# Last block's final four units accumulated as two column halves in separate PSUM banks, with a reworked kernel ending across the tensor, scalar and vector engines

A Trainium2 kernel in raw Bass, reviewed for correctness before it was run.

## The reference

~~~python
import numpy as np
import jax
import jax.numpy as jnp
def _softmax(x, axis=-1):
    return jax.nn.softmax(x, axis=axis)
def _gelu(x):
    return jax.nn.gelu(x, approximate=True)
def _silu(x):
    return jax.nn.silu(x)
def _sigmoid(x):
    return jax.nn.sigmoid(x)
def _layernorm(x, axis=-1, eps=1e-05):
    m = jnp.mean(x, axis=axis, keepdims=True)
    v = jnp.var(x, axis=axis, keepdims=True)
    return (x - m) / jnp.sqrt(v + eps)
def _scatter_add(tgt, idx, src, axis=0):
    return tgt.at[idx].add(src)
def _segment_sum(src, seg, n):
    return jax.ops.segment_sum(src, seg, n)
kernel_name = 'mk_adj_resnorm_d1_adj_r2_64b2d9'
def setup_inputs(seed: int=0):
    np.random.seed(seed)
    _w = jnp.asarray
    def _rec_inputs():
        import jax
        import jax.numpy as jnp
        _gk = jax.random.key(seed)
        x = -0.0002928 + 1 * jax.random.normal(jax.random.fold_in(_gk, 1), (8192, 256), jnp.float32)
        _a = jax.random.bernoulli(jax.random.fold_in(_gk, 2), 0.000244141, (8192, 8192))
        _a = jnp.logical_or(_a, jnp.eye(8192, dtype=bool))
        _af = _a.astype(jnp.float32)
        _af = _af * jax.random.uniform(jax.random.fold_in(_gk, 3), (8192, 8192), jnp.float32, 0.05, 1)
        adj = _af
        return (x, adj)
    x, adj = _rec_inputs()
    def _L0_gnn_setup():
        import jax, jax.numpy as jnp
        import numpy as np
        def _bin_sign(v):
            return jnp.sign(v)
        def _bin_sign_z(v):
            return jnp.maximum(jnp.sign(v), 0.0)
        key = jax.random.key(seed)
        k1, k2, k3 = jax.random.split(key, 3)
        N, D_IN, D_OUT = (4096, 256, 256)
        x = jax.random.normal(k1, (N, D_IN), dtype=jnp.float32)
        support = jax.random.uniform(k2, (N, N), dtype=jnp.float32)
        weight = jax.random.normal(k3, (D_OUT, D_IN), dtype=jnp.float32)
        return {'x': x, 'support': support, 'weight': weight}
    _L0_gnn_all = _L0_gnn_setup()
    _L0_gnn_in = {k: v for k, v in _L0_gnn_all.items() if k in ('weight',)}
    del _L0_gnn_all
    return {'x': x, 'adj': adj, 'L0_gnn_weight': _L0_gnn_in['weight']}
def reference(x, adj, L0_gnn_weight):
    import jax
    import jax.numpy as jnp
    def _L0_gnn_ref(x, support, weight):
        import jax, jax.numpy as jnp
        import numpy as np
        def _bin_sign(v):
            return jnp.sign(v)
        def _bin_sign_z(v):
            return jnp.maximum(jnp.sign(v), 0.0)
        bw = _bin_sign(weight)
        ba = _bin_sign_z(x)
        xw = ba @ bw.T
        out = support @ xw
        return jax.nn.relu(out)
    x = _layernorm(x + _L0_gnn_ref(x, adj, L0_gnn_weight), axis=-1)
    return x
_drawn_inputs = setup_inputs
def setup_inputs(seed=0):
    import zlib
    import numpy as np
    out = dict(_drawn_inputs(seed))
    spreads = {}
    factors = {}
    for name, (base, spread) in spreads.items():
        noise = np.random.default_rng([zlib.crc32(name.encode()), seed]).standard_normal(out[name].shape)
        drawn = base * np.exp(spread * noise) if base else spread * noise
        out[name] = jnp.asarray(drawn.astype(out[name].dtype))
    for name, factor in factors.items():
        out[name] = (out[name] * factor).astype(out[name].dtype)
    return out
~~~

## The kernel before

This version passed the check below.

~~~python
import concourse.bass as bass
from concourse import mybir
from contextlib import ExitStack
P = 128
Q = 32
G = P // Q
BANK = 512
def build(nc, x, adj, w, out):
    f32, f32r, bf16 = mybir.dt.float32, mybir.dt.float32r, mybir.dt.bfloat16
    ALU = mybir.AluOpType
    ACT = mybir.ActivationFunctionType
    N, D = x.shape
    MB = BANK
    NT = MB // Q
    MT = MB // P
    NBLK = N // MB
    DH = D // P
    SLOTS = 4
    CH = 8
    KC = N // CH
    KG = KC // G
    KB = KG // Q
    NCHUNK = NBLK * CH
    UK = 2
    UE = UK * MB
    UPC = KB // UK
    UB = CH * UPC
    UNITS = NBLK * UB
    RING = 6
    V_UNITS = 10
    TP = 4
    EPS = 1e-5
    GK = 4
    GROUPS = CH * KB // GK
    UPG = GK // UK
    STEP_BUFS = 2
    BACK_AT = 4
    PIECES = [(NBLK - 1, range(0, MT // 2)), (NBLK, range(MT // 2, MT))]
    kinds = ["V" if n * V_UNITS % UB < V_UNITS else "P" for n in range(UB)] * NBLK
    before = {k: [0] * (UNITS + 1) for k in "PV"}
    for n, kind in enumerate(kinds):
        for k in "PV":
            before[k][n + 1] = before[k][n] + (k == kind)
    assert "VV" not in "".join(kinds) and kinds[-1] == "P"
    def ordinal(n):
        return before[kinds[n]][n]
    X_PIECES = [(0, GK), (GK, GK)] + [(c * KB, KB) for c in range(1, CH)]
    def piece_of_group(g):
        return g if g < KB // GK else g * GK // KB + 1
    adj_v = adj.rearrange("(b t i) (c g k) -> b c g i t k", t=NT, i=Q, c=CH, g=G)
    x_turn = x.rearrange("(c g b j) d -> c g j b d", c=CH, g=G, b=KB)
    x_rows = x.rearrange("(b m p) d -> b p m d", m=MT, p=P)
    out_rows = out.rearrange("(b m p) d -> b p m d", m=MT, p=P)
    w_rows = w.rearrange("(a p) i -> p a i", p=P)
    ctx = ExitStack()
    with ctx:
        def sb(name, shape, dt):
            return ctx.enter_context(nc.sbuf_tensor(name, shape, dt))
        def sem(name):
            return ctx.enter_context(nc.semaphore(name))
        with nc.sbuf_tensor("x_sb", [P, CH * KB, D], f32) as x_sb:
            pass
        xw = sb("xw", [P, CH * KB, D], f32r)
        raw = sb("raw", [P, SLOTS, NT * KG], f32)
        turned = sb("turned", [P, TP, UE], f32)
        hi = sb("hi", [P, RING, UE], f32r)
        lo = sb("lo", [P, RING, UE], f32r)
        rows = sb("rows", [P, MT, D], f32)
        relu = sb("relu", [P, DH, MB], f32)
        ident = sb("ident", [P, P], f32)
        ident_b = sb("ident_b", [P, P], bf16)
        stats = sb("stats", [P, MT, 6], f32)
        mv = sb("mv", [P, MT, 2], f32)
        std = sb("std", [P, MT], f32)
        rstd = sb("rstd", [P, MT], f32)
        shift = sb("shift", [P, MT], f32)
        eps = sb("eps", [P, 1], f32)
        warm = sb("warm", [P, 1], f32)
        flat = [t.rearrange("p a b -> p (a b)") for t in (relu[:], rows[:])]
        step_x = flat[0].bitcast(bf16).rearrange("p (s k d) -> p s k d", s=STEP_BUFS, k=GK)
        step_xT = flat[1].bitcast(bf16).rearrange("p (s k a n) -> p s k a n", s=2, k=GK, a=DH)
        w_sb, w_neg = (flat[1][:, i * DH * D:(i + 1) * DH * D].rearrange("p (a i) -> p a i", a=DH) for i in range(2))
        sign_w = sb("sign_w", [P, DH, D], bf16)
        sign_wT = sb("sign_wT", [P, DH, D], bf16)
        ps = ctx.enter_context(nc.psum_tensor("ps", [P, 8 * BANK], f32))
        acc = [[ps[:, (2 * h + a) * BANK:(2 * h + a + 1) * BANK] for a in range(DH)] for h in range(2)]
        back = ps[:, 6 * BANK:8 * BANK].rearrange("p (m d) -> p m d", m=MT)
        turned_v = ps[:, 4 * BANK:6 * BANK]
        ps_xw = ps[:, 2 * BANK:4 * BANK].rearrange("p (k d) -> p k d", k=GK)
        ps_xT = [ps[:, b * BANK:(b + 1) * BANK].bitcast(bf16).rearrange("p (k a n) -> p k a n", k=GK, a=DH)
                 for b in (6, 7)]
        ps_wT = ps[:, 4 * BANK:5 * BANK].bitcast(bf16)[:, 0:DH * D].rearrange("p (a d) -> p a d", a=DH)
        w_loaded = sem("w_loaded")
        x_loaded = [sem(f"x_loaded{i}") for i in range(len(X_PIECES))]
        halves_loaded = [sem(f"halves_loaded{i}") for i in range(2)]
        adj_loaded = [sem(f"adj_loaded{s}") for s in range(SLOTS)]
        rows_loaded = sem("rows_loaded")
        rows_stored = sem("rows_stored")
        zeroed = sem("zeroed")
        eps_set = sem("eps_set")
        idents_made = sem("idents_made")
        w_negs = sem("w_negs")
        signs_made = sem("signs_made")
        signs_turned = sem("signs_turned")
        signs_copied = sem("signs_copied")
        steps_made = sem("steps_made")
        steps_turned = sem("steps_turned")
        steps_copied = sem("steps_copied")
        xw_made = sem("xw_made")
        xw_copied = sem("xw_copied")
        units_turned = sem("units_turned")
        his_made = sem("his_made")
        p_los_made = sem("p_los_made")
        v_los_made = sem("v_los_made")
        units_used = sem("units_used")
        first_halves = sem("first_halves")
        relus_made = sem("relus_made")
        relus_turned = sem("relus_turned")
        sums_made = sem("sums_made")
        stats_made = sem("stats_made")
        mvs_made = sem("mvs_made")
        stds_made = sem("stds_made")
        rstds_made = sem("rstds_made")
        shifts_made = sem("shifts_made")
        blocks_done = sem("blocks_done")
        last_piece_done = sem("last_piece_done")
        block = ctx.enter_context(nc.Block())
        LOWER, UPPER = range(0, G // 2), range(G // 2, G)
        def raw_view(ch):
            return raw[:, ch % SLOTS, :].rearrange("p (t k) -> p t k", t=NT)
        def start_chunk(eng, ch, quadrants):
            for g in quadrants:
                eng.dma_start(raw_view(ch)[g * Q:(g + 1) * Q],
                              adj_v[ch // CH, ch % CH, g]).then_inc(adj_loaded[ch % SLOTS], 16)
        def start_half(eng, i, quadrants):
            k0, k1 = i * KG // 2, (i + 1) * KG // 2
            for g in quadrants:
                eng.dma_start(raw_view(0)[g * Q:(g + 1) * Q, :, k0:k1],
                              adj_v[0, 0, g, :, :, k0:k1]).then_inc(halves_loaded[i], 16)
        def start_x(eng, i, quadrants):
            first, count = X_PIECES[i]
            c, k = first // KB, first % KB
            for g in quadrants:
                eng.dma_start(x_sb[g * Q:(g + 1) * Q, first:first + count],
                              x_turn[c, g, :, k:k + count]).then_inc(x_loaded[i], 16)
        def issue_at(ch, half):
            early = 4 + 2 * half if ch < CH else max(CH + 3 - ch, 0) + half
            return max(UPC * (ch - SLOTS + 1) + early, 0)
        def x_at(c, half):
            return max(UPC * c - 9 + 2 * half, 0)
        @block.sync
        def _(sp):
            sp.dma_start(w_sb, w_rows).then_inc(w_loaded, 16)
            for i in range(2):
                start_x(sp, i, LOWER)
                start_half(sp, i, LOWER)
            def load_chunk(ch):
                if ch >= SLOTS:
                    sp.wait_ge(units_turned, (ch - SLOTS + 1) * UPC)
                start_chunk(sp, ch, LOWER)
            def store_rows(b):
                sp.wait_ge(blocks_done, b + 1)
                sp.dma_start(out_rows[b], rows[:]).then_inc(rows_stored, 16)
            def load_rows(b):
                if b == 0:
                    sp.wait_ge(xw_made, GROUPS)
                else:
                    sp.wait_ge(rows_stored, b * 16)
                sp.dma_start(rows[:], x_rows[b]).then_inc(rows_loaded, 16)
            start_x(sp, 2, LOWER)
            load_chunk(1)
            for c in range(2, CH):
                for half in range(2):
                    sp.wait_ge(units_turned, x_at(c, half) + 1)
                    start_x(sp, c + 1, LOWER[half:half + 1])
                    sp.wait_ge(units_turned, issue_at(c, half) + 1)
                    start_chunk(sp, c, LOWER[half:half + 1])
            for b in range(1, NBLK):
                for c in range(CH):
                    load_chunk(b * CH + c)
                    if c == 2 and b >= 2:
                        store_rows(b - 2)
                    if c == 3:
                        load_rows(b - 1)
            store_rows(NBLK - 2)
            load_rows(NBLK - 1)
            for b, ms in PIECES:
                if b == NBLK - 1:
                    sp.wait_ge(blocks_done, NBLK)
                else:
                    sp.wait_ge(last_piece_done, 1)
                sp.dma_start(out_rows[NBLK - 1, :, ms[0]:ms[-1] + 1],
                             rows[:, ms[0]:ms[-1] + 1]).then_inc(rows_stored, 16)
            sp.wait_ge(rows_stored, (NBLK - 1 + len(PIECES)) * 16)
        @block.gpsimd
        def _(pool):
            pool.memset(eps[:], EPS).then_inc(eps_set, 1)
            pool.memset(ident[:], 0.0).then_inc(zeroed, 1)
            pool.memset(ident_b[:], 0.0).then_inc(zeroed, 1)
            pool.wait_ge(zeroed, 2)
            for m in (ident, ident_b):
                pool.affine_select(out=m[:], in_=m[:], compare_op=ALU.not_equal, fill=1.0, base=0,
                                   pattern=[[-1, P]], channel_multiplier=1).then_inc(idents_made, 1)
            for n in range(UNITS):
                if kinds[n] == "P":
                    pool.wait_ge(his_made, n + 1)
                    pool.tensor_tensor(lo[:, n % RING], turned[:, ordinal(n) % TP], hi[:, n % RING].bitcast(f32),
                                       ALU.subtract).then_inc(p_los_made, 1)
        @block.scalar
        def _(act):
            def copy_step(n):
                act.wait_ge(steps_turned, n + 1)
                if n >= 2:
                    act.wait_ge(xw_made, n - 1)
                act.activation(step_xT[:, n % 2], ps_xT[n % 2], ACT.Copy).then_inc(steps_copied, 1)
            def copy_xw(n):
                act.wait_ge(xw_made, n + 1)
                act.activation(xw[:, n * GK:(n + 1) * GK], ps_xw, ACT.Copy).then_inc(xw_copied, 1)
            def make_hi(n):
                act.wait_ge(units_turned, n + 1)
                if n >= RING:
                    act.wait_ge(units_used, n - RING + 1)
                src = turned[:, ordinal(n) % TP] if kinds[n] == "P" else turned_v
                act.activation(hi[:, n % RING], src, ACT.Copy).then_inc(his_made, 1)
            def make_relu(b):
                act.wait_ge(first_halves, b + 1)
                if b:
                    act.wait_ge(relus_turned, b * MT)
                for a in range(DH):
                    if a == 1:
                        act.wait_ge(units_used, (b + 1) * UB)
                    act.activation(relu[:, a], acc[b % 2][a], ACT.Relu).then_inc(relus_made, 1)
            def make_std(n, ms):
                act.wait_ge(mvs_made, n + 1)
                act.activation(std[:, ms], mv[:, ms, 1], ACT.Sqrt, bias=eps[:]).then_inc(stds_made, 1)
            def normalise(n, m, last):
                act.wait_ge(shifts_made, n + 1)
                done = act.activation(rows[:, m], rows[:, m], ACT.Identity,
                                      bias=shift[:, m:m + 1], scale=rstd[:, m:m + 1])
                if last:
                    done.then_inc(blocks_done, 1)
            def ending(b, u):
                if u == RING - 1:
                    make_relu(b)
                if u == 18:
                    make_std(b, slice(0, MT))
                if 22 <= u < 22 + MT:
                    normalise(b, u - 22, u - 22 == MT - 1)
            act.wait_ge(eps_set, 1)
            act.activation(warm[:], eps[:], ACT.Copy)
            for i in range(2):
                start_x(act, i, UPPER)
                start_half(act, i, UPPER)
            start_x(act, 2, UPPER)
            start_chunk(act, 1, UPPER)
            for n in range(UNITS):
                make_hi(n)
                if n == 0:
                    copy_step(1)
                for c in range(2, CH):
                    for half in range(2):
                        if n == x_at(c, half):
                            start_x(act, c + 1, UPPER[half:half + 1])
                for ch in range(2, NCHUNK):
                    for half in range(2):
                        if n == issue_at(ch, half):
                            start_chunk(act, ch, UPPER[half:half + 1])
                if n < UB:
                    g = n // UPG
                    if n % UPG and g >= 1:
                        copy_xw(g)
                    if n % UPG and 1 <= g < GROUPS - 1:
                        copy_step(g + 1)
                else:
                    ending(n // UB - 1, n % UB)
            make_relu(NBLK - 1)
            for n, ms in PIECES:
                make_std(n, slice(ms[0], ms[-1] + 1))
            n, ms = PIECES[0]
            for m in ms:
                normalise(n, m, m == ms[-1])
        @block.vector
        def _(dve):
            dve.wait_ge(w_loaded, 16)
            dve.tensor_scalar(w_neg, w_sb, 0.0, None, ALU.is_lt).then_inc(w_negs, 1)
            dve.wait_ge(w_negs, 1)
            dve.scalar_tensor_tensor(out=sign_w[:], in0=w_sb, scalar=0.0, in1=w_neg,
                                     op0=ALU.is_gt, op1=ALU.subtract).then_inc(signs_made, 1)
            def make_step(n):
                dve.wait_ge(x_loaded[piece_of_group(n)], G * 16)
                if n >= STEP_BUFS:
                    dve.wait_ge(steps_turned, n - STEP_BUFS + 1)
                dve.tensor_scalar(step_x[:, n % STEP_BUFS], x_sb[:, n * GK:(n + 1) * GK], 0.0, None,
                                  ALU.is_gt).then_inc(steps_made, 1)
            def turn(n):
                ch, u = n // UPC, n % UPC
                if ch == 0:
                    if u % 2 == 0:
                        dve.wait_ge(halves_loaded[u // 2], G * 16)
                elif u == 0:
                    dve.wait_ge(adj_loaded[ch % SLOTS], (ch // SLOTS + (ch % SLOTS > 0)) * G * 16)
                if kinds[n] == "P":
                    dst = turned[:, ordinal(n) % TP]
                    if ordinal(n) >= TP:
                        dve.wait_ge(p_los_made, ordinal(n) - TP + 1)
                else:
                    dst = turned_v
                    if n == 0:
                        dve.wait_ge(signs_copied, 1)
                    else:
                        dve.wait_ge(v_los_made, ordinal(n))
                src = raw[:, ch % SLOTS, :].rearrange("p (t k j) -> p k t j", t=NT, j=Q)[:, u * UK:(u + 1) * UK]
                dve.transpose(dst.rearrange("p (k t j) -> p k t j", k=UK, j=Q), src).then_inc(units_turned, 1)
            def make_lo(n):
                dve.wait_ge(his_made, n + 1)
                dve.tensor_tensor(lo[:, n % RING], turned_v[:, :],
                                  hi[:, n % RING].bitcast(f32), ALU.subtract).then_inc(v_los_made, 1)
            def add_rows(ms):
                dve.tensor_tensor(rows[:, ms], back[:, ms], rows[:, ms], ALU.add).then_inc(sums_made, 1)
            def make_stats(n, m):
                dve.wait_ge(sums_made, n + 1)
                dve.bn_stats(stats[:, m], rows[:, m]).then_inc(stats_made, 1)
            def make_mv(m):
                return dve.bn_aggr(mv[:, m], stats[:, m])
            def make_rstd(n, ms):
                dve.wait_ge(stds_made, n + 1)
                dve.reciprocal(rstd[:, ms], std[:, ms]).then_inc(rstds_made, 1)
            def make_shift(n, ms):
                dve.wait_ge(rstds_made, n + 1)
                dve.scalar_tensor_tensor(out=shift[:, ms], in0=mv[:, ms, 0], scalar=-1.0, in1=rstd[:, ms],
                                         op0=ALU.mult, op1=ALU.mult).then_inc(shifts_made, 1)
            def ending(b, u):
                whole = slice(0, MT)
                if u == 13:
                    dve.wait_ge(relus_turned, (b + 1) * MT)
                    dve.wait_ge(rows_loaded, (b + 1) * 16)
                    add_rows(whole)
                if u == 14:
                    for m in range(MT):
                        make_stats(b, m)
                if u == 15:
                    dve.wait_ge(stats_made, (b + 1) * MT)
                if u == 16:
                    for m in range(MT):
                        last = make_mv(m)
                    last.then_inc(mvs_made, 1)
                if u == 20:
                    make_rstd(b, whole)
                if u == 21:
                    make_shift(b, whole)
            make_step(0)
            dve.wait_ge(signs_turned, 1)
            dve.tensor_copy(sign_wT[:], ps_wT).then_inc(signs_copied, 1)
            dve.wait_ge(steps_turned, 1)
            dve.tensor_copy(step_xT[:, 0], ps_xT[0]).then_inc(steps_copied, 1)
            dve.wait_ge(xw_made, 1)
            dve.tensor_copy(xw[:, 0:GK], ps_xw).then_inc(xw_copied, 1)
            for n in range(UNITS):
                turn(n)
                if n == 0:
                    make_step(1)
                if n and kinds[n - 1] == "V":
                    make_lo(n - 1)
                c = n // UPC + 1
                if n % UPC == UPC - 1 and c < CH:
                    for g in range(c * KB // GK, (c + 1) * KB // GK):
                        make_step(g)
                if n >= UB:
                    ending(n // UB - 1, n % UB)
            dve.wait_ge(rows_loaded, NBLK * 16)
            for n, ms in PIECES:
                dve.wait_ge(relus_turned, (NBLK - 1) * MT + ms[-1] + 1)
                add_rows(slice(ms[0], ms[-1] + 1))
                for m in ms:
                    make_stats(n, m)
                dve.wait_ge(stats_made, (NBLK - 1) * MT + ms[-1] + 1)
                for m in ms:
                    last = make_mv(m)
                last.then_inc(mvs_made, 1)
            n, ms = PIECES[0]
            make_rstd(n, slice(ms[0], ms[-1] + 1))
            make_shift(n, slice(ms[0], ms[-1] + 1))
            n, ms = PIECES[1]
            make_rstd(n, slice(ms[0], ms[-1] + 1))
            dve.wait_ge(rstds_made, n + 1)
            for m in ms:
                last = dve.tensor_scalar(rows[:, m], rows[:, m], mv[:, m, 0:1], rstd[:, m:m + 1],
                                         ALU.subtract, ALU.mult)
            last.then_inc(last_piece_done, 1)
        @block.tensor
        def _(pe):
            pe.wait_ge(idents_made, 2)
            pe.wait_ge(signs_made, 1)
            for a in range(DH):
                for i in range(DH):
                    last = pe.transpose(ps_wT[:, i, a * P:(a + 1) * P], sign_w[:, a, i * P:(i + 1) * P], ident_b[:])
            last.then_inc(signs_turned, 1)
            def turn_step(n):
                pe.wait_ge(steps_made, n + 1)
                if n >= 2:
                    pe.wait_ge(steps_copied, n - 1)
                for k in range(GK):
                    for i in range(DH):
                        last = pe.transpose(ps_xT[n % 2][:, k, i], step_x[:, n % STEP_BUFS, k, i * P:(i + 1) * P],
                                            ident_b[:])
                last.then_inc(steps_turned, 1)
            def make_xw(n):
                pe.wait_ge(steps_copied, n + 1)
                if n >= 1:
                    pe.wait_ge(xw_copied, n)
                for k in range(GK):
                    for i in range(DH):
                        last = pe.matmul(ps_xw[:, k], step_xT[:, n % 2, k, i], sign_wT[:, i],
                                         start=(i == 0), stop=(i == DH - 1))
                last.then_inc(xw_made, 1)
            def use_unit(n):
                b, u = n // UB, n % UB
                if b == 0 and u % UPG == 0:
                    pe.wait_ge(xw_copied, u // UPG + 1)
                if u == 0 and b >= 2:
                    pe.wait_ge(relus_made, (b - 1) * DH)
                pe.wait_ge(p_los_made if kinds[n] == "P" else v_los_made, ordinal(n) + 1)
                def product(k, a, part):
                    step = u * UK + k
                    return pe.matmul(acc[b % 2][a], xw[:, step, a * P:(a + 1) * P],
                                     part[:, n % RING, k * MB:(k + 1) * MB],
                                     start=(step == 0 and part is hi), stop=(step == CH * KB - 1 and part is lo))
                if u == UB - 1:
                    for a in range(DH):
                        for k in range(UK):
                            for part in (hi, lo):
                                last = product(k, a, part)
                        if a == 0:
                            last.then_inc(first_halves, 1)
                else:
                    for k in range(UK):
                        for a in range(DH):
                            for part in (hi, lo):
                                last = product(k, a, part)
                last.then_inc(units_used, 1)
            def turn_back(b):
                if b:
                    pe.wait_ge(sums_made, b)
                for a in range(DH):
                    pe.wait_ge(relus_made, b * DH + a + 1)
                    for m in range(MT):
                        last = pe.transpose(back[:, m, a * P:(a + 1) * P], relu[:, a, m * P:(m + 1) * P],
                                            ident[:])
                        if a == DH - 1:
                            last.then_inc(relus_turned, 1)
            turn_step(0)
            pe.wait_ge(signs_copied, 1)
            make_xw(0)
            turn_step(1)
            for n in range(UNITS):
                use_unit(n)
                if n < UB and n % UPG == 0:
                    g = n // UPG
                    if g + 1 < GROUPS:
                        make_xw(g + 1)
                    if g + 2 < GROUPS:
                        turn_step(g + 2)
                if n >= UB and n % UB == BACK_AT:
                    turn_back(n // UB - 1)
            turn_back(NBLK - 1)
_INS = ['x', 'adj', 'L0_gnn_weight']
_OUTS = [((8192, 256), 'float32')]
def kernel(**inputs):
    import numpy as _np
    import concourse.bacc as _bacc
    from concourse import mybir as _mybir
    from concourse.bass_utils import run_bass_kernel_spmd as _run
    nc = _bacc.Bacc("TRN2", target_bir_lowering=False, num_devices=1)
    arrays, args = {}, []
    for name in _INS:
        a = _np.ascontiguousarray(inputs[name])
        arrays[f"in_{name}_dram"] = a
        args.append(nc.dram_tensor(f"in_{name}_dram", a.shape, _mybir.dt.from_np(a.dtype), kind="ExternalInput").ap())
    for i, (shape, dtype) in enumerate(_OUTS):
        dt = _mybir.dt.from_np(_np.dtype(dtype))
        args.append(nc.dram_tensor(f"out_{i}_dram", shape, dt, kind="ExternalOutput").ap())
    build(nc, *args)
    r = _run(nc, [arrays], core_ids=[0])
    got = tuple(r.results[0][f"out_{i}_dram"] for i in range(len(_OUTS)))
    return got[0]
~~~

## The change

The change shortens what runs after the last matmul. For the last block the main accumulation stops four units early, and ScalarE copies it to SBUF while TensorE works through those four units in two 256-column halves held in free PSUM banks. VectorE adds each half's tail to the copied main sum. TensorE turns the first half back while the second half's tail is still running, and the ReLU is folded into the residual add, so the first output piece is normalised and stored earlier.

~~~diff
--- before.py
+++ after.py
@@ -34,8 +34,10 @@
     GROUPS = CH * KB // GK
     UPG = GK // UK
     STEP_BUFS = 2
     BACK_AT = 4
+    TAIL = 4
+    HALF = MB // 2
     PIECES = [(NBLK - 1, range(0, MT // 2)), (NBLK, range(MT // 2, MT))]
     kinds = ["V" if n * V_UNITS % UB < V_UNITS else "P" for n in range(UB)] * NBLK
     before = {k: [0] * (UNITS + 1) for k in "PV"}
     for n, kind in enumerate(kinds):
@@ -85,8 +87,9 @@
         ps = ctx.enter_context(nc.psum_tensor("ps", [P, 8 * BANK], f32))
         acc = [[ps[:, (2 * h + a) * BANK:(2 * h + a + 1) * BANK] for a in range(DH)] for h in range(2)]
         back = ps[:, 6 * BANK:8 * BANK].rearrange("p (m d) -> p m d", m=MT)
         turned_v = ps[:, 4 * BANK:6 * BANK]
+        tail = [[ps[:, b * BANK:b * BANK + HALF] for b in banks] for banks in ((0, 1), (4, 5))]
         ps_xw = ps[:, 2 * BANK:4 * BANK].rearrange("p (k d) -> p k d", k=GK)
         ps_xT = [ps[:, b * BANK:(b + 1) * BANK].bitcast(bf16).rearrange("p (k a n) -> p k a n", k=GK, a=DH)
                  for b in (6, 7)]
         ps_wT = ps[:, 4 * BANK:5 * BANK].bitcast(bf16)[:, 0:DH * D].rearrange("p (a d) -> p a d", a=DH)
@@ -113,8 +116,11 @@
         p_los_made = sem("p_los_made")
         v_los_made = sem("v_los_made")
         units_used = sem("units_used")
         first_halves = sem("first_halves")
+        tail_sums = sem("tail_sums")
+        mains_copied = sem("mains_copied")
+        sums_joined = sem("sums_joined")
         relus_made = sem("relus_made")
         relus_turned = sem("relus_turned")
         sums_made = sem("sums_made")
         stats_made = sem("stats_made")
@@ -272,14 +278,18 @@
                     if n % UPG and 1 <= g < GROUPS - 1:
                         copy_step(g + 1)
                 else:
                     ending(n // UB - 1, n % UB)
-            make_relu(NBLK - 1)
-            for n, ms in PIECES:
-                make_std(n, slice(ms[0], ms[-1] + 1))
+            act.wait_ge(relus_turned, (NBLK - 1) * MT)
+            act.wait_ge(units_used, UNITS - TAIL)
+            for a in range(DH):
+                act.activation(relu[:, a], acc[(NBLK - 1) % 2][a], ACT.Copy).then_inc(mains_copied, 1)
             n, ms = PIECES[0]
+            make_std(n, slice(ms[0], ms[-1] + 1))
             for m in ms:
                 normalise(n, m, m == ms[-1])
+            n, ms = PIECES[1]
+            make_std(n, slice(ms[0], ms[-1] + 1))
         @block.vector
         def _(dve):
             dve.wait_ge(w_loaded, 16)
             dve.tensor_scalar(w_neg, w_sb, 0.0, None, ALU.is_lt).then_inc(w_negs, 1)
@@ -367,21 +377,36 @@
                         make_step(g)
                 if n >= UB:
                     ending(n // UB - 1, n % UB)
             dve.wait_ge(rows_loaded, NBLK * 16)
-            for n, ms in PIECES:
-                dve.wait_ge(relus_turned, (NBLK - 1) * MT + ms[-1] + 1)
-                add_rows(slice(ms[0], ms[-1] + 1))
+            def count(n, ms):
                 for m in ms:
                     make_stats(n, m)
                 dve.wait_ge(stats_made, (NBLK - 1) * MT + ms[-1] + 1)
                 for m in ms:
                     last = make_mv(m)
                 last.then_inc(mvs_made, 1)
+            def join(i, a):
+                half = slice(i * HALF, (i + 1) * HALF)
+                dve.wait_ge(mains_copied, a + 1)
+                dve.wait_ge(tail_sums, i * DH + a + 1)
+                dve.tensor_tensor(relu[:, a, half], tail[i][a], relu[:, a, half], ALU.add).then_inc(sums_joined, 1)
+            def add_piece(n, ms):
+                dve.wait_ge(relus_turned, (NBLK - 1) * MT + ms[-1] + 1)
+                piece = slice(ms[0], ms[-1] + 1)
+                dve.scalar_tensor_tensor(out=rows[:, piece], in0=back[:, piece], scalar=0.0, in1=rows[:, piece],
+                                         op0=ALU.max, op1=ALU.add).then_inc(sums_made, 1)
+                count(n, ms)
+            join(0, 0)
+            join(0, 1)
             n, ms = PIECES[0]
+            add_piece(n, ms)
+            join(1, 0)
+            join(1, 1)
             make_rstd(n, slice(ms[0], ms[-1] + 1))
             make_shift(n, slice(ms[0], ms[-1] + 1))
             n, ms = PIECES[1]
+            add_piece(n, ms)
             make_rstd(n, slice(ms[0], ms[-1] + 1))
             dve.wait_ge(rstds_made, n + 1)
             for m in ms:
                 last = dve.tensor_scalar(rows[:, m], rows[:, m], mv[:, m, 0:1], rstd[:, m:m + 1],
@@ -419,13 +444,15 @@
                     pe.wait_ge(xw_copied, u // UPG + 1)
                 if u == 0 and b >= 2:
                     pe.wait_ge(relus_made, (b - 1) * DH)
                 pe.wait_ge(p_los_made if kinds[n] == "P" else v_los_made, ordinal(n) + 1)
+                last_step = CH * KB - 1 - (TAIL * UK if b == NBLK - 1 else 0)
                 def product(k, a, part):
                     step = u * UK + k
                     return pe.matmul(acc[b % 2][a], xw[:, step, a * P:(a + 1) * P],
                                      part[:, n % RING, k * MB:(k + 1) * MB],
-                                     start=(step == 0 and part is hi), stop=(step == CH * KB - 1 and part is lo))
+                                     start=(step == 0 and part is hi),
+                                     stop=(step == last_step and part is lo))
                 if u == UB - 1:
                     for a in range(DH):
                         for k in range(UK):
                             for part in (hi, lo):
@@ -437,8 +464,44 @@
                         for a in range(DH):
                             for part in (hi, lo):
                                 last = product(k, a, part)
                 last.then_inc(units_used, 1)
+            def use_tail():
+                for i in range(2):
+                    n0 = i * HALF
+                    for n in range(UNITS - TAIL, UNITS):
+                        if i == 0:
+                            pe.wait_ge(p_los_made if kinds[n] == "P" else v_los_made, ordinal(n) + 1)
+                        if i == 1 and n == UNITS - TAIL:
+                            pe.wait_ge(v_los_made, ordinal(UNITS - 3) + 1)
+                        def product(k, a, part):
+                            step = n % UB * UK + k
+                            return pe.matmul(tail[i][a], xw[:, step, a * P:(a + 1) * P],
+                                             part[:, n % RING, k * MB + n0:k * MB + n0 + HALF],
+                                             start=(n == UNITS - TAIL and k == 0 and part is hi),
+                                             stop=(step == CH * KB - 1 and part is lo))
+                        if n < UNITS - 1:
+                            for k in range(UK):
+                                for a in range(DH):
+                                    for part in (hi, lo):
+                                        product(k, a, part)
+                        else:
+                            for a in range(DH):
+                                for k in range(UK):
+                                    for part in (hi, lo):
+                                        last = product(k, a, part)
+                                last.then_inc(tail_sums, 1)
+                        if i == 1 and n == UNITS - TAIL + 1:
+                            turn_piece(0)
+                turn_piece(1)
+            def turn_piece(i):
+                for a in range(DH):
+                    pe.wait_ge(sums_joined, i * DH + a + 1)
+                    for m in PIECES[i][1]:
+                        last = pe.transpose(back[:, m, a * P:(a + 1) * P], relu[:, a, m * P:(m + 1) * P],
+                                            ident[:])
+                        if a == DH - 1:
+                            last.then_inc(relus_turned, 1)
             def turn_back(b):
                 if b:
                     pe.wait_ge(sums_made, b)
                 for a in range(DH):
@@ -451,9 +514,9 @@
             turn_step(0)
             pe.wait_ge(signs_copied, 1)
             make_xw(0)
             turn_step(1)
-            for n in range(UNITS):
+            for n in range(UNITS - TAIL):
                 use_unit(n)
                 if n < UB and n % UPG == 0:
                     g = n // UPG
                     if g + 1 < GROUPS:
@@ -461,9 +524,11 @@
                     if g + 2 < GROUPS:
                         turn_step(g + 2)
                 if n >= UB and n % UB == BACK_AT:
                     turn_back(n // UB - 1)
-            turn_back(NBLK - 1)
+            pe.wait_ge(sums_made, NBLK - 1)
+            pe.wait_ge(relus_made, (NBLK - 1) * DH)
+            use_tail()
 _INS = ['x', 'adj', 'L0_gnn_weight']
 _OUTS = [((8192, 256), 'float32')]
 def kernel(**inputs):
     import numpy as _np
~~~

## The check

The check is the build for the chip, then a run in the instruction-level simulator with its race detector on. The run must end, and the outputs must be finite and agree with the reference within bounds. The ways it can end:

A. it passes
B. a data race: two accesses to the same memory (SBUF, PSUM or DRAM) that nothing orders, a PSUM bank conflict among them
C. a semaphore race: a wait that different increments can meet, or an increment or clear that is not ordered with a wait and can change what the wait sees
D. deadlock or hang: instructions wait on each other for ever, whether the build finds the cycle, the simulator stops, or the run times out
E. NaN or inf turns up in an output or on the way
F. wrong values: finite, but they differ from the reference by more than the check allows
G. a read of memory that was never written or still holds another tile's data, or an access out of bounds
H. the build refuses the kernel: no space, an operand or instruction that the hardware rules do not allow, or a check of the builder such as low-precision accumulation
I. the chip stops the program with an error

## The review, before the run

Sizes: `UNITS`=512, `UB`=32, `NBLK`=16, `MT`=4, `DH`=2, `RING`=6. The tail is units 508 to 511, whose kinds are P, V, P, P (28·10%32=24, 29→2, 30→12, 31→22).

**PSUM banks (the place that deserves the least trust).**
- Block 15 accumulates in banks 2 and 3. `tail[0]` is in banks 0 and 1, which held block 14. ScalarE's last read of them is `make_relu(14)`, and `pe.wait_ge(relus_made, (NBLK - 1) * DH)` is 30, exactly what 15 calls give.
- `tail[1]` is in banks 4 and 5, which are `turned_v`. The last V unit is 509, with ordinal 159. PE waits for `v_los_made` 160. `make_lo(509)` runs at n=510, after waiting on `his_made` 510, so both the ScalarE and the VectorE read are closed. Units 510 and 511 are P and go through SBUF `turned`.
- `back` piece 0 is bank 6 and piece 1 is bank 7. PE waits `sums_made` 15 before either. While VectorE reads bank 6, PE writes only banks 4 and 5.
- The mains copy reads banks 2 and 3, which PE no longer writes after unit 507.
- `join(i,0)` reads bank 0 or 4 while PE may still finish bank 1 or 5. `tail_sums` rises after each `a`, so no bank is shared.

**Accumulation flags.**
- The main group stops at step 55 (63−8), which is unit 27, the last one given to `use_unit`.
- Each tail bank gets `start` once, at unit 508, k=0, hi, and `stop` at step 63, lo.
- All four tail groups have their own bank, so no `start` clears another group's bits. The transposes placed between them go to bank 6.

**Semaphore counts.**
- `units_used` reaches 508. ScalarE waits 508, and `make_hi(511)` needs only 506.
- `first_halves` reaches 15, and the wait for 16 is gone with `make_relu(15)`.
- `relus_turned` goes 60, then 62, then 64. VectorE waits 62 and 64.
- `tail_sums` reaches 4, `mains_copied` 2 and `sums_joined` 4, matching the waits.
- `stats_made` waits are 62 and 64. `mvs_made` and `stds_made` are 16 and 17. `blocks_done` reaches 16.
- Each of these semaphores is raised by one engine, in order.

**Deadlock.**
- PE stops at `turn_piece(0)` until `join(0,1)`. That join needs `tail_sums` 2, already given, and the ScalarE copies, which need only unit 507 and block 14's transposes.
- VectorE's `add_piece(15)` needs `turn_piece(0)`. `join(1,*)` then needs units 510 and 511, which PE runs next without waiting.
- VectorE's `make_rstd(15)` needs `make_std(15)`, which ScalarE issues straight after the copies. ScalarE's second `make_std` comes after `normalise`, whose `make_shift(15)` VectorE issues before `add_piece(16)`. There is no cycle.

**Buffers in flight.**
- Tail slots in `hi` and `lo` are 4, 5, 0 and 1. No later unit overwrites them, so the second pass is safe.
- `relu` is rewritten only after `relus_turned` 60. `join(1,*)` writes columns 256–511 after `relus_turned` 62, when PE has read 0–255, and PE reads each `a` of them only after its `sums_joined`.
- ScalarE normalises `rows[:, 0:2]` while VectorE writes `rows[:, 2:4]`. `mv`, `std` and `rstd` are split by the same columns.
- Block 14's readers of `rows` and `rstd` are closed by `rows_loaded` 256, which follows `blocks_done` 15 and the store.
- VectorE reads after its own writes are held by `sums_made`, `stats_made` and `rstds_made`.

**Layout and numerics.**
- A unit's columns are (k, t, i), so `k * MB + n0` with width 256 selects block rows 0–255 or 256–511. These are m=0,1 and m=2,3, matching `PIECES`.
- `relu` now holds signed sums. The transpose carries them, and `op0=ALU.max` against 0.0 followed by `add` gives relu plus x.
- Splitting the fp32 sum only changes rounding.

**Operands.** Each new VectorE instruction takes one PSUM tensor and one SBUF tensor, all fp32. This meets the Trainium skill's "PSUM — Partial Sum Buffer" limit of one PSUM tensor input. The matmuls are 256 wide, inside one bank.

Chances: A 91, B 3, C 1, D 1, E 0.5, F 1.5, G 0.5, H 1, I 0.5.

Forecast: A

## The result

The version passed the check. It also gave the right result on a Trainium2 chip.

## An earlier try

An earlier version of this change failed with a data race:

~~~text
PsumBankConflict: PSUM bank conflict (core 0): Activation READ(ps) and the earlier PE WRITE(ps) both use PSUM bank 2, partitions 0-31, and nothing orders them: the earlier instruction is PE instruction #4477 and engine Activation is only synchronized with PE instructions through #4472. Two engines may not access one 2048-byte PSUM bank within the same 32-partition quadrant at the same time, reads included and whether or not their bytes overlap (here partitions 0-127 on PE and 0-127 on Activation): the bank is one single-ported RAM per partition and the hardware does not arbitrate. On trn2 the NEFF runs to completion and NRT reports TRAINIUM_NC_ERROR_TYPE_PSUM_COLLISION (NRT_EXEC_COMPLETED_WITH_ERR, code 1004), a colliding read can return corrupted data and a colliding Activation or DVE write is mostly dropped; measured for every pairing of a PE write, an Activation read or write and a DVE read or write in one block, clean across quadrants and across banks. Order the two with a semaphore wait, or put them on different banks. (neuron-cc's scheduler fences such pairs, in a pass concourse does not run; Tile serializes the accesses to each PSUM bank.)
[cut]
~~~

From that version to this one:

~~~diff
--- before.py
+++ after.py
@@ -36,6 +36,7 @@
     STEP_BUFS = 2
     BACK_AT = 4
     TAIL = 4
+    HALF = MB // 2
     PIECES = [(NBLK - 1, range(0, MT // 2)), (NBLK, range(MT // 2, MT))]
     kinds = ["V" if n * V_UNITS % UB < V_UNITS else "P" for n in range(UB)] * NBLK
     before = {k: [0] * (UNITS + 1) for k in "PV"}
@@ -87,6 +88,7 @@
         acc = [[ps[:, (2 * h + a) * BANK:(2 * h + a + 1) * BANK] for a in range(DH)] for h in range(2)]
         back = ps[:, 6 * BANK:8 * BANK].rearrange("p (m d) -> p m d", m=MT)
         turned_v = ps[:, 4 * BANK:6 * BANK]
+        tail = [[ps[:, b * BANK:b * BANK + HALF] for b in banks] for banks in ((0, 1), (4, 5))]
         ps_xw = ps[:, 2 * BANK:4 * BANK].rearrange("p (k d) -> p k d", k=GK)
         ps_xT = [ps[:, b * BANK:(b + 1) * BANK].bitcast(bf16).rearrange("p (k a n) -> p k a n", k=GK, a=DH)
                  for b in (6, 7)]
@@ -116,6 +118,8 @@
         units_used = sem("units_used")
         first_halves = sem("first_halves")
         tail_sums = sem("tail_sums")
+        mains_copied = sem("mains_copied")
+        sums_joined = sem("sums_joined")
         relus_made = sem("relus_made")
         relus_turned = sem("relus_turned")
         sums_made = sem("sums_made")
@@ -275,19 +279,14 @@
                         copy_step(g + 1)
                 else:
                     ending(n // UB - 1, n % UB)
-            def make_relu_piece(i):
-                n0, n1 = PIECES[i][1][0] * P, (PIECES[i][1][-1] + 1) * P
-                for a in range(DH):
-                    act.wait_ge(tail_sums, i * DH + a + 1)
-                    act.activation(relu[:, a, n0:n1], acc[(NBLK - 1) % 2][a][:, n0:n1],
-                                   ACT.Relu).then_inc(relus_made, 1)
             act.wait_ge(relus_turned, (NBLK - 1) * MT)
-            make_relu_piece(0)
+            act.wait_ge(units_used, UNITS - TAIL)
+            for a in range(DH):
+                act.activation(relu[:, a], acc[(NBLK - 1) % 2][a], ACT.Copy).then_inc(mains_copied, 1)
             n, ms = PIECES[0]
             make_std(n, slice(ms[0], ms[-1] + 1))
             for m in ms:
                 normalise(n, m, m == ms[-1])
-            make_relu_piece(1)
             n, ms = PIECES[1]
             make_std(n, slice(ms[0], ms[-1] + 1))
         @block.vector
@@ -379,17 +378,30 @@
                 if n >= UB:
                     ending(n // UB - 1, n % UB)
             dve.wait_ge(rows_loaded, NBLK * 16)
-            def add_piece(n, ms):
-                dve.wait_ge(relus_turned, (NBLK - 1) * MT + ms[-1] + 1)
-                add_rows(slice(ms[0], ms[-1] + 1))
+            def count(n, ms):
                 for m in ms:
                     make_stats(n, m)
                 dve.wait_ge(stats_made, (NBLK - 1) * MT + ms[-1] + 1)
                 for m in ms:
                     last = make_mv(m)
                 last.then_inc(mvs_made, 1)
+            def join(i, a):
+                half = slice(i * HALF, (i + 1) * HALF)
+                dve.wait_ge(mains_copied, a + 1)
+                dve.wait_ge(tail_sums, i * DH + a + 1)
+                dve.tensor_tensor(relu[:, a, half], tail[i][a], relu[:, a, half], ALU.add).then_inc(sums_joined, 1)
+            def add_piece(n, ms):
+                dve.wait_ge(relus_turned, (NBLK - 1) * MT + ms[-1] + 1)
+                piece = slice(ms[0], ms[-1] + 1)
+                dve.scalar_tensor_tensor(out=rows[:, piece], in0=back[:, piece], scalar=0.0, in1=rows[:, piece],
+                                         op0=ALU.max, op1=ALU.add).then_inc(sums_made, 1)
+                count(n, ms)
+            join(0, 0)
+            join(0, 1)
             n, ms = PIECES[0]
             add_piece(n, ms)
+            join(1, 0)
+            join(1, 1)
             make_rstd(n, slice(ms[0], ms[-1] + 1))
             make_shift(n, slice(ms[0], ms[-1] + 1))
             n, ms = PIECES[1]
@@ -433,11 +445,13 @@
                 if u == 0 and b >= 2:
                     pe.wait_ge(relus_made, (b - 1) * DH)
                 pe.wait_ge(p_los_made if kinds[n] == "P" else v_los_made, ordinal(n) + 1)
+                last_step = CH * KB - 1 - (TAIL * UK if b == NBLK - 1 else 0)
                 def product(k, a, part):
                     step = u * UK + k
                     return pe.matmul(acc[b % 2][a], xw[:, step, a * P:(a + 1) * P],
                                      part[:, n % RING, k * MB:(k + 1) * MB],
-                                     start=(step == 0 and part is hi), stop=(step == CH * KB - 1 and part is lo))
+                                     start=(step == 0 and part is hi),
+                                     stop=(step == last_step and part is lo))
                 if u == UB - 1:
                     for a in range(DH):
                         for k in range(UK):
@@ -452,17 +466,19 @@
                                 last = product(k, a, part)
                 last.then_inc(units_used, 1)
             def use_tail():
-                b, first = NBLK - 1, UNITS - TAIL
-                for i, (_, ms) in enumerate(PIECES):
-                    n0, n1 = ms[0] * P, (ms[-1] + 1) * P
-                    for n in range(first, UNITS):
+                for i in range(2):
+                    n0 = i * HALF
+                    for n in range(UNITS - TAIL, UNITS):
                         if i == 0:
                             pe.wait_ge(p_los_made if kinds[n] == "P" else v_los_made, ordinal(n) + 1)
+                        if i == 1 and n == UNITS - TAIL:
+                            pe.wait_ge(v_los_made, ordinal(UNITS - 3) + 1)
                         def product(k, a, part):
                             step = n % UB * UK + k
-                            return pe.matmul(acc[b % 2][a][:, n0:n1], xw[:, step, a * P:(a + 1) * P],
-                                             part[:, n % RING, k * MB + n0:k * MB + n1],
-                                             start=False, stop=(step == CH * KB - 1 and part is lo))
+                            return pe.matmul(tail[i][a], xw[:, step, a * P:(a + 1) * P],
+                                             part[:, n % RING, k * MB + n0:k * MB + n0 + HALF],
+                                             start=(n == UNITS - TAIL and k == 0 and part is hi),
+                                             stop=(step == CH * KB - 1 and part is lo))
                         if n < UNITS - 1:
                             for k in range(UK):
                                 for a in range(DH):
@@ -474,13 +490,12 @@
                                     for part in (hi, lo):
                                         last = product(k, a, part)
                                 last.then_inc(tail_sums, 1)
-                        if i == 1 and n == UNITS - 2:
+                        if i == 1 and n == UNITS - TAIL + 1:
                             turn_piece(0)
                 turn_piece(1)
             def turn_piece(i):
-                b = NBLK - 1
                 for a in range(DH):
-                    pe.wait_ge(relus_made, b * DH + i * DH + a + 1)
+                    pe.wait_ge(sums_joined, i * DH + a + 1)
                     for m in PIECES[i][1]:
                         last = pe.transpose(back[:, m, a * P:(a + 1) * P], relu[:, a, m * P:(m + 1) * P],
                                             ident[:])
@@ -511,6 +526,7 @@
                 if n >= UB and n % UB == BACK_AT:
                     turn_back(n // UB - 1)
             pe.wait_ge(sums_made, NBLK - 1)
+            pe.wait_ge(relus_made, (NBLK - 1) * DH)
             use_tail()
 _INS = ['x', 'adj', 'L0_gnn_weight']
 _OUTS = [((8192, 256), 'float32')]
~~~

## Why

**What the earlier try decides.** Its tail passes wrote `acc[b % 2][a][:, n0:n1]`, so the second half went into banks 2 and 3 next to the first half. ScalarE read the first half there with `make_relu_piece(0)` once `tail_sums` reached 1. The detector then reported an Activation read and a PE write on bank 2.

The instruction numbers fit the loops, if each matmul takes one number. #4472 would be the last matmul of `a == 0` in the first pass. The four matmuls of `a == 1` would be #4473 to #4476. #4477 would then be the second pass's first matmul, which goes back to bank 2. The columns were disjoint, but the bank was not.

**Main sum.** In this version PE stops writing banks 2 and 3 after unit 507. ScalarE copies them after `act.wait_ge(units_used, UNITS - TAIL)`, which is 508, exactly what `for n in range(UNITS - TAIL)` raises. A wait for 512 would hang. `use_tail` never raises `units_used`, so the copies, the joins and `turn_piece(0)` would all stand still (not run).

**First tail, banks 0 and 1.** Block 14's sums lived there, and ScalarE's `make_relu(14)` was their last reader. `pe.wait_ge(relus_made, (NBLK - 1) * DH)` is 30. PE had already met that value in `turn_back(14)`, after unit 484, which waits for 29 and 30. The new line restates an order that exists.

**Second tail, banks 4 and 5.** These are `turned_v`, last used by unit 509, the last V unit, with ordinal 159. `make_lo(509)` follows `his_made` 510, so `v_los_made` 160 covers both readers. The first pass already waits for 160 at unit 509, so the extra wait in the second pass also repeats an order. The choice of pass does matter. With banks 4 and 5 in the first pass, unit 508's matmuls would wait only for its `p_los_made`, and nothing would hold them behind unit 509's use of `turned_v` (not run).

**One bank per group.** Each tail group fills 256 of 512 columns, so two would fit in one bank. Packed that way, the second group's `start` would clear the first group's written-bits, and `join(0, 0)` would read a bank that PE still writes for `a == 1` (not run). With `((0, 1), (4, 5))`, the order `for a` outside `for k` on the last unit, and `tail_sums` raised per `a`, neither can happen.

**Turning back.** Piece 0 fills bank 6 and piece 1 bank 7, so the two pieces share no bank. `pe.wait_ge(sums_made, NBLK - 1)` is 15, block 14's add.

**Numbers.** Relu must follow the full sum. ScalarE therefore copies with `ACT.Copy`, `join` adds the signed tail, and `op0=ALU.max, op1=ALU.add` applies relu after the transpose. `ACT.Relu` on the partial sum could lose negative parts (not run).

**Not settled.** The runs do not show which of the new waits are necessary, since none was left out. They show no time gained.

## On a chip

The version also ran on a Trainium2 chip and gave the right result, which a simulator pass alone leaves open. The Trainium skill's "PSUM — Partial Sum Buffer" says that cleared accumulation bits give wrong numbers without any error, so one right result supports the bank and `start` choices on the chip. Nothing shown says how many chip runs there were or how close in time the engines came.

## The review in hindsight

The forecast of A was right. The deciding step was the bank map under "PSUM banks": the mains copy reads banks 2 and 3, "which PE no longer writes after unit 507", and each tail group has a bank of its own. The earlier try failed on exactly that point, with the second half's matmuls going back into the bank that ScalarE was reading. Calling this the place that deserves the least trust was therefore well aimed.

There is one small gap. The review rests banks 0 and 1 on the new wait for `relus_made` 30 and banks 4 and 5 on `v_los_made` 160, without noting that PE has met both values earlier, in `turn_back(14)` and at unit 509 of the first pass. This does not change the forecast, but it shows which lines carry the order.

## What to carry to other kernels

When an accumulation is split so that another engine can read one part while TensorE works on the next, map every concurrent read and write to a PSUM bank number. Disjoint columns of one bank are not enough; the earlier try failed on them. Give each open group its own bank, find that bank's last previous readers and writers on other engines, and count the wait that covers them. When a loop is cut short, recount every semaphore that its trips used to raise.
